# A change to a kernel

A Trainium2 kernel in raw Bass. Each change is traced through the code before it is run; then its result is given, and at the end why.

## The inputs

The reference program's inputs, by name, type and shape:

~~~text
x: float32 [16, 128, 256]
ctx_2048: float32 [16, 128, 256]
mask_BxS2_bk0: bool [16, 128]
L0_xattn_wq: float32 [256, 256]
L0_xattn_bq: float32 [256]
L0_xattn_wkv: float32 [512, 256]
L0_xattn_bkv: float32 [512]
L0_xattn_wp: float32 [256, 256]
L0_xattn_bp: float32 [256]
L0_ffn_attn_norm_w: float32 [256]
L0_ffn_q_w: float32 [2048, 256]
L0_ffn_k_w: float32 [512, 256]
L0_ffn_v_w: float32 [512, 256]
L0_ffn_o_w: float32 [256, 2048]
L0_ffn_q_norm_w: float32 [128]
L0_ffn_k_norm_w: float32 [128]
L0_ffn_ffn_norm_w: float32 [256]
L0_ffn_gate_w: float32 [8, 256]
L0_ffn_wg: float32 [8, 176, 256]
L0_ffn_wu: float32 [8, 176, 256]
L0_ffn_wd: float32 [8, 256, 176]
L1_ffn_w_gate: float32 [1024, 256]
L1_ffn_w_up: float32 [1024, 256]
L1_ffn_w_down: float32 [256, 1024]
L1_ffn_subln_weight: float32 [1024]
L2_xattn_q_w: float32 [256, 256]
L2_xattn_q_b: float32 [256]
L2_xattn_k_w: float32 [256, 256]
L2_xattn_k_b: float32 [256]
L2_xattn_v_w: float32 [256, 256]
L2_xattn_v_b: float32 [256]
L2_xattn_k_img_w: float32 [256, 256]
L2_xattn_k_img_b: float32 [256]
L2_xattn_v_img_w: float32 [256, 256]
L2_xattn_v_img_b: float32 [256]
L2_xattn_o_w: float32 [256, 256]
L2_xattn_o_b: float32 [256]
L2_xattn_norm_q_w: float32 [256]
L2_xattn_norm_k_w: float32 [256]
L2_xattn_norm_k_img_w: float32 [256]
L2_ffn_A: float32 [64, 16, 256]
L2_ffn_B: float32 [64, 256, 16]
L2_ffn_W: float32 [256, 256]
L2_ffn_bias: float32 [256]
L3_xattn_Wq: float32 [256, 256]
L3_xattn_bq: float32 [256]
L3_xattn_Wkv: float32 [256, 512]
L3_xattn_bkv: float32 [512]
L3_xattn_Wp: float32 [256, 256]
L3_xattn_bp: float32 [256]
L3_ffn_gate_w: float32 [8, 256]
L3_ffn_expert_gate: float32 [8, 176, 256]
L3_ffn_expert_up: float32 [8, 176, 256]
L3_ffn_expert_down: float32 [8, 256, 176]
L3_ffn_shared_gate: float32 [352, 256]
L3_ffn_shared_up: float32 [352, 256]
L3_ffn_shared_down: float32 [256, 352]
~~~

## The kernel

This version passes the check below. Parts that the changes do not touch are left out, as marked.

~~~python
import itertools
from contextlib import ExitStack
import concourse.bass as bass
from concourse import mybir
F32 = mybir.dt.float32
BF16 = mybir.dt.bfloat16
F16 = mybir.dt.float16
U16 = mybir.dt.uint16
U8 = mybir.dt.uint8
ALU = mybir.AluOpType
ACT = mybir.ActivationFunctionType
X = mybir.AxisListType.X
# ... lines 13 to 20 left out
E, I, ISH = 8, 176, 352
# ... lines 22 to 42 left out
def words(layout):
    return sum(layout.values())
def part(arena, layout, name):
    names = list(layout)
    at = sum(layout[k] for k in names[:names.index(name)])
# ... lines 48 to 100 left out
def credit(nc, k, sems, **first):
    for c, (name, count) in enumerate(first.items()):
        nc.vector.memset(k["scratch"][:, 8 + c:9 + c], 0.0).then_inc(sems[name], count)
# ... lines 104 to 106 left out
    for which, dram in hand["next"]:
# ... lines 108 to 115 left out
def xatt0(nc, k, x_in, x_out, ctx_T, arena, load_next, hand):
    XR, XB, CR = 4, 9, 4
    with ExitStack() as ctx:
        def sb(name, shape, dt=F32):
            return ctx.enter_context(nc.sbuf_tensor("xatt0_" + name, shape, dt))
# ... lines 121 to 569 left out
def gqa(nc, k, x_in, hid_out, spread, arena, routing, bi, load_next, hand):
# ... lines 571 to 576 left out
    NB = B * P * 2 // P + E - 1
    WORDS = XW
    SPLIT = [(0, 4), (4, 8), (8, 12), (12, 15), (15, B)]
    RING = 8
    with ExitStack() as ctx:
        def sb(name, shape, dt=F32):
            return ctx.enter_context(nc.sbuf_tensor("gqa_" + name, shape, dt))
# ... lines 584 to 598 left out
        sent = k["sent"][0]
        TOK = k["psum"][:, 7, D:2 * D]
        LOGITS = k["psum"][:, 7, 0:E]
        PLACES = [k["psum"][:, 7 if n < 3 else 4, 32:32 + 4 * E].rearrange("p (t e) -> p t e", e=E) for n in range(len(SPLIT))]
        TOTAL = k["psum"][:, 4, 128:128 + E]
        before = sb("before", [P, P], BF16)
# ... lines 605 to 607 left out
        count = sb("count", [P, NB])
        cum = sb("cum", [P, len(SPLIT) + 1, E], BF16)
# ... lines 610 to 621 left out
        be = sb("be", [P, 6, E])
# ... lines 623 to 648 left out
        def x_ready(eng, t):
            if t < PAIR:
                eng.wait_ge(k["first_loaded"], hand["first"])
            else:
                eng.wait_ge(s[f"x_loaded{t % XR}"], (t // XR + (t % XR >= PAIR)) * 16)
        def at(stage, t):
            if 0 <= t < B:
                stage(t)
        def sent_before(eng, t):
            if t >= RING:
                eng.wait_ge(sent[f"scattered{t // 4 % 2}"], 8 * 16)
        @block.sync
        def _(sp):
            def load(t):
                if t < PAIR:
                    return
                if t >= B - PAIR and hand["last"]:
                    sp.wait_ge(k["last_stored"], hand["last"])
                if t >= XR:
                    sp.wait_ge(s["normed"], t - XR + 1)
                sp.dma_start(x_tile(t), x_in[t]).then_inc(s[f"x_loaded{t % XR}"], 16)
            def store(t):
                sp.wait_ge(s["y"], t + 1)
                sp.dma_start(hid_out[t], y[:, t % 2]).then_inc(k["last_stored"] if t >= B - PAIR else s[f"stored{t % 2}"], 16)
            start_next, finish_next = load_next
            for t in range(XR):
                load(t)
            start_next(sp, s["weights_next"])
            for i in range(-3, B + 1):
                at(load, i + 6)
                at(store, i - 1)
                if i >= 0:
                    clear_rows(sp, k, 1, i)
                if i == 8:
                    sp.wait_ge(s["normed"], PAIR)
                    sp.wait_ge(s["stored0"], 16)
                    sp.wait_ge(s["stored1"], 16)
                    hand_on(sp, k, hand)
            for j in range(2):
                sp.wait_ge(s[f"stored{j}"], (B // 2 - 1) * 16)
            finish_next(sp, s["weights_next"])
        @block.gpsimd
        def _(pool):
            def causal_mask():
                nc.gpsimd.memset(cmask[:], 0.0).then_inc(s["mask_made"], 1)
                pool.wait_ge(s["mask_made"], 1)
                nc.gpsimd.affine_select(out=cmask[:], in_=cmask[:], compare_op=ALU.is_ge, fill=NEG, base=0,
                                        pattern=[[-1, P]], channel_multiplier=1).then_inc(s["mask_made"], 1)
            def rstd(t):
                pool.wait_ge(s["var"], t + 1)
                nc.gpsimd.tensor_tensor(sm[:, t % 2, 1:2], sm[:, t % 2, 0:1], k["neg_half"][:], ALU.pow).then_inc(s["rstd"], 1)
            def rms(t):
                pool.wait_ge(s["ms_eps"], t + 1)
                nc.gpsimd.tensor_tensor(sm[:, t % 2, 5:6], sm[:, t % 2, 4:5], k["neg_half"][:], ALU.pow).then_inc(s["rms"], 1)
            def scale(t):
                j = t % 2
                pool.wait_ge(s["q_eps"], t + 1)
                nc.gpsimd.tensor_tensor(nq[:, j, 1], nq[:, j, 0], k["neg_half"][:].to_broadcast([P, HQK]), ALU.pow).then_inc(s["q_rms"], 1)
                pool.wait_ge(s["roped"], t + 1)
                pool.wait_ge(s["q_rms"], t + 1)
                nc.gpsimd.tensor_tensor(ra[:, j], ra[:, j], nq[:, j, 1].unsqueeze(2).to_broadcast([P, HQK, GD]), ALU.mult).then_inc(s["qk_scaled"], 1)
            def routing_tables():
                nc.gpsimd.memset(every[:], 1.0).then_inc(s["r_bounds"], 1)
                pool.wait_ge(s["r_bounds"], 1)
                nc.gpsimd.affine_select(out=before[:], in_=every[:], compare_op=ALU.is_gt, fill=0.0, base=0, pattern=[[1, P]], channel_multiplier=-1)
                nc.gpsimd.iota(index[:], pattern=[[-1, E]], base=E, channel_multiplier=0, allow_small_or_imprecise_dtypes=True)
                nc.gpsimd.iota(cum[:, 0], pattern=[[B, E]], base=0, channel_multiplier=0, allow_small_or_imprecise_dtypes=True)
                nc.gpsimd.iota(upto[:], pattern=[[1, E], [-1, E]], base=1, channel_multiplier=0, allow_small_or_imprecise_dtypes=True)
                nc.gpsimd.iota(count[:], pattern=[[1, NB]], base=0, channel_multiplier=0, allow_small_or_imprecise_dtypes=True).then_inc(s["r_tables"], 1)
            def row_rstd(t):
                pool.wait_ge(s["r_var"], t + 1)
                nc.gpsimd.tensor_tensor(sm2[:, t % 2, 1:2], sm2[:, t % 2, 0:1], k["neg_half"][:], ALU.pow).then_inc(s["r_rstd"], 1)
            def tag(t):
                sent_before(pool, t)
                nc.gpsimd.iota(rowed[:, t % RING, :, D].bitcast(mybir.dt.int32), pattern=[[B * P, 2]], base=t * P, channel_multiplier=1).then_inc(s["r_tagged"], 1)
            def scatter(n, tiles):
                if n == 0:
                    pool.wait_ge(k["rows_cleared"], (B + 1) * 16)
                pool.wait_ge(s["placed"], n + 1)
                pool.wait_ge(s["weights"], n + 1)
# ... lines 729 to 734 stand in the diff
            for i in range(-4, B):
                at(row_rstd, i - 1)
                at(tag, i - 1)
                ready = [n for n, (a, b) in enumerate(SPLIT) if b + 3 == i]
                for n in ready:
                    scatter(n, range(SPLIT[n][0], SPLIT[n][0] + 2))
                at(rms, i + 3)
                for n in ready:
                    scatter(n, range(SPLIT[n][0] + 2, SPLIT[n][1]))
                at(scale, i + 2)
                at(rstd, i + 4)
                if i == -3:
                    causal_mask()
                    clear_spent(nc, k)
                if i == -1:
                    routing_tables()
            row_rstd(B - 1)
            tag(B - 1)
            for n in (3, 4):
                scatter(n, range(*SPLIT[n]))
        @block.scalar
        def _(act):
            def turned_h(t):
                act.wait_ge(s["hT_psum"], t + 1)
                nc.scalar.copy(hT[:].rearrange("p c m -> p (c m)"), HT).then_inc(s["hT"], 1)
            def keys(t):
                act.wait_ge(s["k_psum"], t + 1)
                if t >= 1:
                    act.wait_ge(s["roped"], t)
                nc.scalar.copy(qs[:, GH:HQK], KV.rearrange("p (h d) -> p h d", d=GD))
                nc.scalar.activation(rb[:, GH:HQK], KV.rearrange("p (h d) -> p h d", d=GD), ACT.Square).then_inc(s["k_copied"], 1)
            def queries(t):
                for b in range(4):
                    act.wait_ge(s["q_psum"], t * 4 + b + 1)
                    nc.scalar.copy(qs[:, 4 * b:4 * b + 4], S[:, b])
                    nc.scalar.activation(rb[:, 4 * b:4 * b + 4], S[:, b], ACT.Square).then_inc(s["q_copied"], 1)
            def values(t):
                act.wait_ge(s["v_psum"], t + 1)
                if t >= 3:
                    act.wait_ge(s["oT_psum"], (t - 2) * 4)
                nc.scalar.copy(v[:, t % 3].rearrange("p h d -> p (h d)"), KV).then_inc(s["v_copied"], 1)
            def turned_qk(t, groups):
                for g in groups:
                    n = t * GROUPS + g
                    act.wait_ge(s["turned"], n + 1)
                    nc.scalar.copy(qkT[:, 4 * KF[g]:4 * KF[g] + 4], TP[:, n % 2]).then_inc(s["evacuated"], 1)
            def exp(t, groups):
                for b in groups:
                    act.wait_ge(s["shifted"], t * 4 + b + 1)
                    for g in range(4 * b, 4 * b + 4):
                        last = nc.scalar.activation(pr[:, g], pr[:, g], ACT.Exp, bias=mx[:, 0, g:g + 1], scale=-1.0, accum_out=mx[:, 1, g:g + 1])
                    last.then_inc(s["exped"], 1)
            def turned_p(t, groups):
                for g in groups:
                    n = t * GROUPS + QG + g
                    act.wait_ge(s["turned"], n + 1)
                    if t >= 1:
                        act.wait_ge(s["y_psum"], t)
                    nc.scalar.copy(pT[:, 4 * g:4 * g + 4], TP[:, n % 2]).then_inc(s["evacuated"], 1)
            def attended(t):
                for b in range(4):
                    act.wait_ge(s["oT_psum"], t * 4 + b + 1)
                    nc.scalar.copy(oT[:, 4 * b:4 * b + 4], S[:, b]).then_inc(s["oT"], 1)
            def turned_tok(t):
                act.wait_ge(s["r_turned"], t + 1)
                if t >= 1:
                    act.wait_ge(s["r_logits"], t)
                nc.scalar.copy(tokT[:].rearrange("p c m -> p (c m)"), TOK).then_inc(s["r_tokT"], 1)
            def second_rows(t):
                act.wait_ge(s["r_tok"], t + 1)
                nc.scalar.copy(rowed[:, t % RING, 1, 0:D], rowed[:, t % RING, 0, 0:D]).then_inc(s["r_copied"], 1)
            def route_exp(n):
                m = SPLIT[n][1] - SPLIT[n][0]
                act.wait_ge(s["r_shifted"], n + 1)
                if n >= 1:
                    act.wait_ge(s["chosen"], n)
                nc.scalar.activation(rt[:, 1, 0:m], rt[:, 0, 0:m], ACT.Exp).then_inc(s["r_exped"], 1)
            for i in range(-2, B):
                at(turned_h, i + 2)
                at(lambda t: turned_qk(t, range(0, 2)), i)
                at(keys, i + 2)
# ... lines 816 to 830 left out
                for n, (a, b) in enumerate(SPLIT):
# ... lines 832 to 835 left out
            route_exp(len(SPLIT) - 1)
        @block.vector
        def _(dve):
# ... lines 839 to 913 left out
            steps = itertools.count(1)
# ... lines 915 to 935 left out
            def keep_logits(t):
                dve.wait_ge(s["r_logits"], t + 1)
                n = [n for n, (a, b) in enumerate(SPLIT) if a <= t < b][0]
                nc.vector.tensor_copy(rt[:, 5, t - SPLIT[n][0]], LOGITS).then_inc(s["r_kept"], 1)
            def shift(n):
                a, b = SPLIT[n]
# ... lines 942 to 948 left out
            def pick_expert(n, c):
                m = SPLIT[n][1] - SPLIT[n][0]
# ... lines 951 to 967 left out
            def weigh(n):
                a, b = SPLIT[n]
# ... lines 970 to 978 left out
            def place(n):
                a, b = SPLIT[n]
# ... lines 981 to 988 left out
            def blocks():
                total, near, blocks_e, lead, ends = (be[:, m] for m in range(5))
                eb = [P, NB, E]
                dve.wait_ge(s["rank_psum"], len(SPLIT))
# ... lines 993 to 998 left out
                chained(nc.vector.tensor_tensor(bc[:], ends.unsqueeze(1).to_broadcast(eb), count[:].unsqueeze(2).to_broadcast(eb), ALU.is_le))
# ... lines 1000 to 1003 left out
                chained(nc.vector.tensor_tensor(bs[:, 3], bs[:, 1], count[:], ALU.add))
                chained(nc.vector.tensor_scalar(bs[:, 3], bs[:, 3], float(P), None, ALU.mult))
                nc.vector.tensor_copy(bi[:], bs[:, 2:4]).then_inc(s["block_table"], 1)
            for i in range(-4, B + 1):
# ... lines 1008 to 1010 left out
                for n, (a, b) in enumerate(SPLIT):
# ... lines 1012 to 1019 left out
                for n, (a, b) in enumerate(SPLIT):
# ... lines 1021 to 1025 left out
                if i < B:
                    at(keep_logits, i - 1)
                    for n, (a, b) in enumerate(SPLIT):
# ... lines 1029 to 1045 left out
        def _(pe):
# ... lines 1047 to 1124 left out
            def rank(n):
                a, b = SPLIT[n]
# ... lines 1127 to 1142 left out
            def project(t):
                if t >= 1:
                    pe.wait_ge(s["y"], t)
                    pe.wait_ge(s["r_kept"], t)
                    done = sum(b + 2 <= t for a, b in SPLIT[:3])
# ... lines 1148 to 1154 left out
            for i in range(-2, B):
# ... lines 1156 to 1165 left out
                for n, (a, b) in enumerate(SPLIT[:3]):
# ... lines 1167 to 1176 left out
def mixture0(nc, k, x_in, src_in, out, spread, taken, arena, spare, bi, load_next, hand, ternary):
    NB = B * P * 2 // P + E - 1
# ... lines 1179 to 1182 left out
    with ExitStack() as ctx:
        def sb(name, shape, dt=F32):
            return ctx.enter_context(nc.sbuf_tensor("moe0_" + name, shape, dt))
# ... lines 1186 to 1194 left out
        sent = k["sent"][0]
# ... lines 1196 to 1223 left out
        def _(sp):
# ... lines 1225 to 1232 left out
            def load_rows(n, at):
                if n >= RR_:
                    sp.wait_ge(sent[f"kept_stored{n % YR}"], (n - RR_) // YR * 16 + 16)
# ... lines 1236 to 1245 left out
            sp.wait_ge(sent["scattered0"], 18 * 16)
            sp.wait_ge(sent["scattered1"], 14 * 16)
# ... lines 1248 to 1261 left out
            for r in range(YR):
                sp.wait_ge(sent[f"kept_stored{r}"], (NB - r + YR - 1) // YR * 16)
# ... lines 1264 to 1277 left out
        def _(pool):
# ... lines 1279 to 1293 left out
            def send_back(n):
                pool.wait_ge(s["block_kept"], n + 1)
                nc.gpsimd.indirect_dma_start(out=taken[:, :], out_offset=bass.IndirectOffsetOnAxis(ap=rows[:, n % RR_, D:D + 1].bitcast(mybir.dt.int32), axis=0),
                                             in_=yk[:, n % YR], in_offset=None, bounds_check=TAKEN - 1, oob_is_err=False).then_inc(sent[f"kept_stored{n % YR}"], 16)
# ... lines 1298 to 1343 left out
        def _(dve):
# ... lines 1345 to 1364 left out
            def block_keep(n):
                dve.wait_ge(s["block_y"], n + 1)
                if n >= YR:
                    dve.wait_ge(sent[f"kept_stored{n % YR}"], n // YR * 16)
# ... lines 1369 to 1433 left out
def mixture3(nc, k, x_in, src_in, out, spread, taken, arena, spare, hand):
    NB = B * P * 2 // P + E - 1
# ... lines 1436 to 1443 left out
    with ExitStack() as ctx:
        def sb(name, shape, dt=F32):
            return ctx.enter_context(nc.sbuf_tensor("moe3_" + name, shape, dt))
# ... lines 1447 to 1456 left out
        sent = k["sent"][1]
# ... lines 1458 to 1471 left out
        before = sb("before", [P, P], BF16)
# ... lines 1473 to 1475 left out
        count = sb("count", [P, NB])
# ... lines 1477 to 1494 left out
        be = sb("be", [P, 6, E])
# ... lines 1496 to 1509 left out
        acc = spare[:, 16 * D:20 * D].rearrange("p (r t d) -> p r t d", r=2, t=PAIR)
        y = k["y"][:, hand["side"]].rearrange("p (r j d) -> p r j d", r=2, j=PAIR)
        block = ctx.enter_context(nc.Block())
        def flat(t):
            return t.rearrange("p j d -> p (j d)")
        def pair(t, i):
            return t[:, i * PAIR:(i + 1) * PAIR]
        def h_pair(i):
            return k["head"][:, 1] if i == 0 else ht[:, i % 2]
        def h_ready(eng, i):
            if i == 0:
                eng.wait_ge(k["first_loaded"], hand["first"])
            else:
                eng.wait_ge(s[f"h_loaded{i % 2}"], (i // 2 + (i % 2 > 0)) * 16)
        def group_after(i):
            return [g for g, (a, b) in enumerate(GROUPS) if b == (i + 1) * PAIR]
        @block.sync
        def _(sp):
            def load_h(i):
                if i == NI - 1:
                    sp.wait_ge(k["last_stored"], hand["last"])
                if i >= 2:
                    sp.wait_ge(s["srcT_psum"], i - 1)
                sp.dma_start(h_pair(i), pair_of(src_in, i)).then_inc(s[f"h_loaded{i % 2}"], 16)
            def load_x(r, a, b):
                sp.dma_start(xk[:, a:b], x_in[a:b].rearrange("t p d -> p t d")).then_inc(s[f"x_loaded{r}"], 16)
            def load_rows(n, at):
                if n >= RR_:
                    sp.wait_ge(sent[f"kept_stored{n % YR}"], (n - RR_) // YR * 16 + 16)
                sp.dma_start(rows[:, n % RR_], spread[bass.ds(at, P)]).then_inc(s[f"rows_loaded{n % RR_}"], 16)
            def collect(i):
                if i >= 4:
                    sp.wait_ge(s["y"], i - 3)
                for c in range(2):
                    first = (c * B + i * PAIR) * P
                    sp.dma_start(yg[:, i % 4, c], taken[first:first + PAIR * P].rearrange("(t p) d -> p t d", p=P)).then_inc(s[f"gathered{i % 4}"], 16)
            def store(i):
                sp.wait_ge(s["y"], i + 1)
                sp.dma_start(pair_of(out, i), y[:, i % 2]).then_inc(s[f"stored{i % 2}"], 16)
            load_h(1)
            load_x(0, 2, 4)
            load_x(1, 4, 8)
            load_x(2, 8, 16)
            for i in range(2, NI):
                load_h(i)
            sp.wait_ge(s["block_table"], 1)
            places = [sp.value_load(bi[0:1, 1, n:n + 1], min_val=0, max_val=ROWS_SPREAD - P) for n in range(RR_)]
            sp.wait_ge(sent["scattered"], 2 * B * 16)
            for n in range(NB):
                load_rows(n, places[n] if n < RR_ else sp.value_load(bi[0:1, 1, n:n + 1], min_val=0, max_val=ROWS_SPREAD - P))
            for r in range(YR):
                sp.wait_ge(sent[f"kept_stored{r}"], (NB - r + YR - 1) // YR * 16)
            for i in range(4):
                collect(i)
            for i in range(NI):
                store(i)
                if i + 4 < NI:
                    collect(i + 4)
            for r in range(2):
                sp.wait_ge(s[f"stored{r}"], NI // 2 * 16)
        @block.gpsimd
        def _(pool):
            def bias(i):
                if i == 0:
                    pool.wait_ge(k["first_loaded"], hand["first"])
                elif i == 1:
                    pool.wait_ge(s["x_loaded0"], 16)
                elif i == 2:
                    pool.wait_ge(s["x_loaded1"], 16)
                elif i == 4:
                    pool.wait_ge(s["x_loaded2"], 16)
                x = k["head"][:, 0] if i == 0 else pair(xk, i)
                nc.gpsimd.tensor_tensor(pair(xk, i), x, w("bp").unsqueeze(1).to_broadcast([P, PAIR, D]), ALU.add).then_inc(s["biased"], 1)
            def rstd(i):
                pool.wait_ge(s["var"], i + 1)
                nc.gpsimd.tensor_tensor(sm[:, 1], sm[:, 0], k["neg_half"][:].to_broadcast([P, PAIR]), ALU.pow).then_inc(s["rstd"], 1)
            def scatter(g, tiles):
                if g == 0:
                    pool.wait_ge(k["rows_cleared"], 2 * (B + 1) * 16)
                pool.wait_ge(s["placed"], g + 1)
# ... lines 1590 to 1595 stand in the diff
            def send_back(n):
                pool.wait_ge(s["block_kept"], n + 1)
                nc.gpsimd.indirect_dma_start(out=taken[:, :], out_offset=bass.IndirectOffsetOnAxis(ap=rows[:, n % RR_, D:D + 1].bitcast(mybir.dt.int32), axis=0),
                                             in_=yk[:, n % YR], in_offset=None, bounds_check=TAKEN - 1, oob_is_err=False).then_inc(sent[f"kept_stored{n % YR}"], 16)
            bias(0)
            nc.gpsimd.iota(rowed[:, :, :, D].bitcast(mybir.dt.int32), pattern=[[P, B], [B * P, 2]], base=0, channel_multiplier=1)
            nc.gpsimd.memset(every[:], 1.0).then_inc(s["bounds"], 1)
            pool.wait_ge(s["bounds"], 1)
            nc.gpsimd.affine_select(out=before[:], in_=every[:], compare_op=ALU.is_gt, fill=0.0, base=0, pattern=[[1, P]], channel_multiplier=-1)
            nc.gpsimd.iota(index[:], pattern=[[-1, E]], base=E, channel_multiplier=0, allow_small_or_imprecise_dtypes=True)
            nc.gpsimd.iota(cum[:, 0], pattern=[[B, E]], base=0, channel_multiplier=0, allow_small_or_imprecise_dtypes=True)
            nc.gpsimd.iota(upto[:], pattern=[[1, E], [-1, E]], base=1, channel_multiplier=0, allow_small_or_imprecise_dtypes=True)
            nc.gpsimd.iota(count[:], pattern=[[1, NB]], base=0, channel_multiplier=0, allow_small_or_imprecise_dtypes=True).then_inc(s["tables"], 1)
            bias(1)
            for i in range(NI):
                rstd(i)
                if i == 0:
                    clear_spent(nc, k)
                for j in (2 * i + 2, 2 * i + 3):
                    if j < NI:
                        bias(j)
                if 4 <= i < 8:
                    g, first = (i - 4) // 2, 2 * (i - 4)
                    scatter(g, range(first, first + 2))
            for g in (2, 3):
                scatter(g, range(*GROUPS[g]))
            for n in range(NB):
                send_back(n)
        @block.scalar
        def _(act):
            def turned_src(i):
                act.wait_ge(s["srcT_psum"], i + 1)
                if i >= 1:
                    act.wait_ge(s["p_psum"], i)
                nc.scalar.copy(srcT[:].rearrange("p j c m -> p (j c m)"), SRC).then_inc(s["srcT"], 1)
            def turned_tok(i):
                act.wait_ge(s["tokT_psum"], i + 1)
                nc.scalar.copy(pair(tokT, i).rearrange("p j c m -> p (j c m)"), TOK).then_inc(s["tokT"], 1)
            def second_rows(i):
                act.wait_ge(s["tok"], i + 1)
                nc.scalar.copy(pair(rowed, i)[:, :, 1, 0:D], pair(rowed, i)[:, :, 0, 0:D]).then_inc(s["copied"], 1)
            def exp(g):
                a, b = GROUPS[g]
                act.wait_ge(s["shifted"], g + 1)
                nc.scalar.activation(rt[:, 1, a:b], rt[:, 0, a:b], ACT.Exp).then_inc(s["exped"], 1)
            def shared_silu(t):
                act.wait_ge(s["g_psum"], t + 1)
                if t >= 1:
                    act.wait_ge(s["shared_h"], t)
                nc.scalar.activation(sg[:], GB, ACT.Silu).then_inc(s["silu"], 1)
            def shared_turned(t):
                act.wait_ge(s["turned_shared"], t + 1)
                if t >= 1:
                    act.wait_ge(s["shared_y"], t)
                nc.scalar.copy(hsT[:, 0:2].rearrange("p c m -> p (c m)"), ST[:, 0:2 * P])
                last = SHARED_CHUNKS[2][1]
                nc.scalar.copy(hsT[0:last, 2], ST[0:last, 2 * P:3 * P]).then_inc(s["shared_hT"], 1)
            def copy_rows(n):
                act.wait_ge(s["rows_turned"], n + 1)
                if n >= 2:
                    act.wait_ge(s["block_gu"], n - 1)
                nc.scalar.copy(rowsT[:, n % 2].rearrange("p c m -> p (c m)"), ROWS).then_inc(s["rows_copied"], 1)
            def block_silu(n):
                act.wait_ge(s["block_gu"], n + 1)
                if n >= 2:
                    act.wait_ge(s["block_h"], n - 1)
                nc.scalar.activation(bsg[:, n % 2], GU[n % 2][:, 0:I], ACT.Silu).then_inc(s["block_silu"], 1)
            def copy_hidden(n):
                act.wait_ge(s["hidden_turned"], n + 1)
                if n >= 2:
                    act.wait_ge(s["block_y"], n - 1)
                nc.scalar.copy(bhT[:, n % 2].rearrange("p c m -> p (c m)"), HT).then_inc(s["hidden_copied"], 1)
            for i in range(NI + 1):
                if i < NI:
                    turned_src(i)
                if 2 <= i < NI:
                    shared_silu(i - 1)
                if i >= 1:
                    turned_tok(i - 1)
                    second_rows(i - 1)
                    if i == 1:
# ... lines 1677 to 1696 left out
        def _(dve):
            steps = itertools.count(1)
# ... lines 1699 to 1764 left out
            def blocks():
# ... lines 1766 to 1774 left out
                chained(nc.vector.tensor_tensor(bc[:], ends.unsqueeze(1).to_broadcast(eb), count[:].unsqueeze(2).to_broadcast(eb), ALU.is_le))
# ... lines 1776 to 1779 left out
                chained(nc.vector.tensor_tensor(bs[:, 3], bs[:, 1], count[:], ALU.add))
# ... lines 1781 to 1796 left out
            def block_keep(n):
                dve.wait_ge(s["block_y"], n + 1)
                if n >= YR:
                    dve.wait_ge(sent[f"kept_stored{n % YR}"], n // YR * 16)
# ... lines 1801 to 2020 left out
def xatt2(nc, k, x_in, x_out, ctx_T, arena, load_next, hand):
    XR, XB, CR = 4, 10, 5
    with ExitStack() as ctx:
        def sb(name, shape, dt=F32):
            return ctx.enter_context(nc.sbuf_tensor("xatt2_" + name, shape, dt))
# ... lines 2026 to 2394 left out
def arrow(nc, k, x_in, x_out, arena, load_next, hand):
    AC = AR * RR // P
    TOP = 4
    XR, XB = 4, 7
    with ExitStack() as ctx:
        def sb(name, shape, dt=F32):
            return ctx.enter_context(nc.sbuf_tensor("arrow_" + name, shape, dt))
# ... lines 2402 to 2412 left out
        count = sb("count", [P, TOP])
# ... lines 2414 to 2472 left out
        def _(pool):
            nc.gpsimd.iota(index[:], pattern=[[-1, AR]], base=AR, channel_multiplier=0, allow_small_or_imprecise_dtypes=True)
            nc.gpsimd.iota(count[:], pattern=[[1, TOP]], base=1, channel_multiplier=0, allow_small_or_imprecise_dtypes=True).then_inc(s["tables"], 1)
# ... lines 2476 to 2523 left out
        def _(dve):
# ... lines 2525 to 2542 left out
            def route(t):
# ... lines 2544 to 2554 left out
                nc.vector.tensor_scalar(pick, count[:], am[:, j, 0:1], float(TOP), ALU.add, ALU.is_equal).then_inc(s["pick"], 1)
# ... lines 2556 to 2628 left out
def qkv3(nc, k, x_in, ctx_T, qT_out, steps, KT, V, v_step, arena, load_next, hand, qT, qt):
    W3 = 3 * 32
    XR, CR = 4, 4
    with ExitStack() as ctx:
        def sb(name, shape, dt=F32):
            return ctx.enter_context(nc.sbuf_tensor("qkv3_" + name, shape, dt))
# ... lines 2635 to 2909 left out
def attend3(nc, k, qT_in, steps, out, KT, V, v_step, arena, load_next, hand, qt):
# ... lines 2911 to 2919 left out
    with ExitStack() as ctx:
        def sb(name, shape, dt=F32):
            return ctx.enter_context(nc.sbuf_tensor("attend3_" + name, shape, dt))
# ... lines 2923 to 2945 left out
        turned_ahead = [sum(not by_dma(v) for v in range(u)) for u in range(NU)]
        turned_units = [u for u in range(NU) if not by_dma(u)]
        landed_ahead = [sum(by_dma(v) for v in range(u % ER, u, ER)) for u in range(NU)]
# ... lines 2949 to 2951 left out
        def evacuated(eng, u):
            eng.wait_ge(s["tail"], tail.index(u) + 1) if u in tail else eng.wait_ge(s["evacuated"], turned_ahead[u] + 1 - sum(v < u for v in tail))
# ... lines 2954 to 3118 left out
def mask_bit(nc, k, x_in, x_out, ctx_T, ctx_rows, masks, arena, load_next, hand, ternary):
# ... lines 3120 to 3124 left out
    with ExitStack() as ctx:
        def sb(name, shape, dt=F32):
            return ctx.enter_context(nc.sbuf_tensor("mbit_" + name, shape, dt))
# ... lines 3128 to 3525 left out
def build(nc, x, ctx_T, out, packs):
# ... lines 3527 to 3532 left out
    with ExitStack() as ctx:
# ... lines 3534 to 3549 left out
        sent = [{n: ctx.enter_context(nc.semaphore(f"mixture{i}_{n}")) for n in ("scattered", "scattered0", "scattered1", "kept_stored0", "kept_stored1", "kept_stored2", "kept_stored3")}
                for i in (0, 3)]
        k = dict(scratch=scratch, ready=ready, psum=psum, ident=ident, ident_b=ident_b, neg_half=neg_half,
                 head=head, y=ys, first_loaded=first_loaded, last_stored=last_stored, zeros=zeros, spread=spread,
                 rows_cleared=rows_cleared, sent=sent, held=[])
# ... lines 3555 to 3690 left out
~~~

## The check

Each version is built for the chip and then run in the instruction-level simulator with its race detector on. The run must end, and the outputs must be finite and agree with the reference within bounds. A version can fail by a data race, a semaphore race, a deadlock, NaN or inf, wrong values, a read of memory that it has not written, or a refusal by the build. The simulator fills memory that was never written with NaN and refuses most reads of bytes that still belong to an earlier tile.

## Change 1, to the kernel above

~~~diff
--- before.py
+++ after.py
@@ -729,6 +729,9 @@
                 for t in tiles:
                     pool.wait_ge(s["r_copied"], t + 1)
                     pool.wait_ge(s["r_tagged"], t + 1)
+                    count = sum(2 * (min(b, t) - a) for a, b in SPLIT[n % 2:n + 1:2] if a < t)
+                    if count and n < 3:
+                        pool.wait_ge(sent[f"scattered{n % 2}"], count * 16)
                     for c in range(2):
                         nc.gpsimd.indirect_dma_start(out=spread[:, :], out_offset=bass.IndirectOffsetOnAxis(ap=at_i[:, c, t:t + 1], axis=0),
                                                      in_=rowed[:, t % RING, c], in_offset=None).then_inc(sent[f"scattered{n % 2}"], 16)
@@ -1590,6 +1593,8 @@
                 pool.wait_ge(s["weights"], g + 1)
                 for t in tiles:
                     pool.wait_ge(s["copied"], t // PAIR + 1)
+                    if 1 <= t < 8:
+                        pool.wait_ge(sent["scattered"], 2 * t * 16)
                     for c in range(2):
                         nc.gpsimd.indirect_dma_start(out=spread[:, :], out_offset=bass.IndirectOffsetOnAxis(ap=at_i[:, c, t:t + 1], axis=0),
                                                      in_=rowed[:, t, c], in_offset=None).then_inc(sent["scattered"], 16)
~~~

### Trace

1. Hunk by hunk.
   - `gqa`, Pool's `scatter(n, tiles)`: a Python number `count` is computed, and for `n < 3` Pool waits on `scattered{n % 2}` of `k["sent"][0]` before the two indirect DMAs of tile t.
   - `mixture3`, Pool's `scatter(g, tiles)`: for t = 1 to 7 Pool waits on `scattered` of `k["sent"][1]` for `2 * t * 16`.
   - No buffer, bank, shape or DMA operand changes.

2. Names. `gqa` already has `count = sb("count", [P, NB])`. Does the new assignment damage it? `count = sum(...)` sits inside `def scatter`, so it is local to that function. The printed lines of `scatter` never use the tile, and the new line reads `count` only after assigning it. `routing_tables()` and `blocks()` are sibling functions and still see the tile. The `a, b` of the generator stay inside the generator. `sent` is bound by `sent = k["sent"][0]` in `gqa` and by `sent = k["sent"][1]` in `mixture3`. The semaphore dictionary in `build` contains `scattered`, `scattered0` and `scattered1`. All names resolve.

3. Value of B. `mixture0` waits for `scattered0` at 18*16 and `scattered1` at 14*16. Groups 0, 2, 4 hold 4 + 4 + (B - 15) tiles and groups 1, 3 hold 4 + 3 = 7. Two DMAs per tile give 14 on the odd side, and 18 on the even side when B = 16.

4. Counts in `gqa`, by hand.
   - n = 0, slice `SPLIT[0:1:2]` = [(0,4)]. t = 0: 0 < 0 is false, count 0, no wait. t = 1: 2, wait 32. t = 3: 6, wait 96. DMAs issued on `scattered0` by then: 0, 2, 6.
   - n = 1, slice `SPLIT[1:2:2]` = [(4,8)]. t = 4: 0, no wait. t = 5: wait 32 on `scattered1`. t = 7: 6, wait 96. Issued: 0, 2, 6.
   - n = 2, slice `SPLIT[0:3:2]` = [(0,4),(8,12)]. t = 8: 2*4 = 8, wait 128. t = 9: 10, wait 160. t = 11: 14, wait 224. Issued: 8, 10, 14.
   - n = 3, 4: skipped by `n < 3`.

   Each wait asks for exactly what this queue has already issued with that name.

5. Could splitting the calls break the order? The loop calls `scatter(n, range(a, a + 2))`, then `at(rms, i + 3)`, then `scatter(n, range(a + 2, b))`. With b + 3 == i, groups 0, 1, 2 run at i = 7, 11, 15; group 3 would need i = 18, so it runs after the loop with group 4. Tiles go out in the order 0 to 15, matching the sums, which do not depend on the call boundary.

6. Can Pool block itself? Every DMA counted stands earlier in the Pool stream and has passed its own waits (`placed`, `weights`, `r_copied`, `r_tagged` among them). The Trainium skill's DMA page says SDMA engines do not wait on semaphores; an issued transfer completes without any further instruction. So the stall is finite, and the later `rms`, `scale` and `rstd` are only delayed. No cycle forms.

7. Can different increments meet a new wait? The DMA page warns that with two DMAs sharing a semaphore an intermediate value does not say which has landed. Here 32 is the whole of two DMAs, 128 of eight, and nothing later can increment before the wait passes, because Pool issues the next one behind it. Thus the value is reached only when all have landed.

8. The older waiters on these names: `sent_before` asks for 8*16. Pool's `tag(8..11)` runs at i = 9 to 12, before group 2 starts at i = 15, so `scattered0` tops out at 128 there. `tag(12..15)` reads `scattered1`, whose eight DMAs of group 1 left at i = 11; group 3 starts after `tag(B - 1)`. Final totals stay 18 and 14. Uses of `sent_before` on other engines are left out; the new waits add order to the DMAs and remove none.

9. `mixture3`. i = 4: g = 0, tiles 0, 1; i = 5: g = 0, tiles 2, 3; i = 6: g = 1, tiles 4, 5; i = 7: g = 1, tiles 6, 7. t = 0 has no wait; t = 1 waits 32 with 2 issued; t = 4 waits 128 with 8 issued; t = 7 waits 224 with 14 issued. Groups 2 and 3 come later; `GROUPS` is left out, but a tile below 8 in them would have been issued already above, and SP's total `2 * B * 16` counts each tile once. The total stays 512.

10. Starting value and clears. A clear of `sent` between the scatters would upset the sums; `clear_spent` runs at i == -3 in `gqa` and i == 0 in `mixture3`, before any scatter. Its body is left out.

11. Weighing. Both hunks only add waits, each equal to the increments already issued on that queue. The riskiest is n = 2, t = 8, which spans two groups, and `SPLIT[n % 2:n + 1:2]` with `min(b, t) - a` gives it exactly 8. The forecast is a pass.

Verdict before the run: it passes the check (chance of passing: 94 in 100).

### Result

The version passed the check. It also gave the right result on a Trainium2 chip.

## Why change 1 passed

A near version failed with a semaphore race:

~~~text
SemaphoreRace: Pool (I-3503) waits for semaphore $106 mixture0_scattered0 >= 16, which can be met by Pool (I-3495) (incremented it to 16) and also by Pool (I-3498) (incremented it to 32): on hardware the wait may pass after either.
~~~

From that version to this one:

~~~diff
--- before.py
+++ after.py
@@ -730,8 +730,8 @@
                     pool.wait_ge(s["r_copied"], t + 1)
                     pool.wait_ge(s["r_tagged"], t + 1)
+                    count = sum(2 * (min(b, t) - a) for a, b in SPLIT[n % 2:n + 1:2] if a < t)
+                    if count and n < 3:
+                        pool.wait_ge(sent[f"scattered{n % 2}"], count * 16)
                     for c in range(2):
-                        count = sum(2 * (min(b, t) - a) for a, b in SPLIT[n % 2:n + 1:2] if a < t) + c
-                        if count >= 2:
-                            pool.wait_ge(sent[f"scattered{n % 2}"], (count - 1) * 16)
                         nc.gpsimd.indirect_dma_start(out=spread[:, :], out_offset=bass.IndirectOffsetOnAxis(ap=at_i[:, c, t:t + 1], axis=0),
                                                      in_=rowed[:, t % RING, c], in_offset=None).then_inc(sent[f"scattered{n % 2}"], 16)
@@ -1594,7 +1594,7 @@
                 for t in tiles:
                     pool.wait_ge(s["copied"], t // PAIR + 1)
+                    if 1 <= t < 8:
+                        pool.wait_ge(sent["scattered"], 2 * t * 16)
                     for c in range(2):
-                        if 2 * t + c >= 2:
-                            pool.wait_ge(sent["scattered"], (2 * t + c - 1) * 16)
                         nc.gpsimd.indirect_dma_start(out=spread[:, :], out_offset=bass.IndirectOffsetOnAxis(ap=at_i[:, c, t:t + 1], axis=0),
                                                      in_=rowed[:, t, c], in_offset=None).then_inc(sent["scattered"], 16)
~~~

The message and the DMA page show the case that decides, two DMAs in flight on one semaphore: a wait on a semaphore that in-flight DMAs share is sound only if each of their increments that it does not count is ordered after the wait or after the increments it counts. Here each wait meets that. In `gqa`, `count = sum(2 * (min(b, t) - a) ...)` gives 2, 4, 6 for t = 1 to 3, 2, 4, 6 for t = 5 to 7, and 8, 10, 12, 14 for t = 8 to 11. These equal the DMAs Pool has already issued on that name, and the next increments stand behind the wait. The easiest place to break is t = 8, where the sum must carry group 0's eight DMAs.

The near version waited inside the `c` loop for `(count - 1) * 16`. At t = 1, c = 0, count is 2, so it waited for 16 with two DMAs in flight. The message shows that: `mixture0_scattered0 >= 16` can be met by I-3495 or by I-3498, likely tile 0's c = 0 and c = 1. Waiting for `count * 16`, once before both DMAs, removes the choice.

The second hunk has the same form: `(2 * t + c - 1) * 16` asks for 16 with two issued at t = 1, c = 0, and `2 * t * 16` asks for 32. No race at that place is shown: the message names only `mixture0_scattered0`.

The trace in hindsight. The forecast was right. Steps 4, 7 and 9 decided it: counts equal the DMAs issued, and no later increment can come before the wait passes. Recounted, 2, 6 for n = 0 at t = 1, 3, then 8, 10, 14 for n = 2 at t = 8, 9, 11, and 32, 128, 224 in `mixture3` all agree. Step 8 left other uses of `sent_before` open, step 9 the unprinted `GROUPS`, and step 10 the body of `clear_spent`; the pass settles these for the simulator's check, and the chip run gave the right result.

To carry over. When a throttle wait is added on a semaphore that several in-flight DMAs raise, count the DMAs issued before it on every trip: the wait must ask for all of them, except any that are ordered after the ones it counts, since otherwise a lower value can be met by more than one of them.
